# A change to a kernel

A Trainium2 kernel in Tile for eight cores. Each change is traced through the code before it is run; then its result is given, and at the end why.

## The inputs

From the reference program:

~~~python
kernel_name = 'mk_conv_preact_d2_conv_nchw512_6dc32e'
_drawn_inputs = setup_float32
def setup_float32(seed: int = 0):
    np.random.seed(seed)
    _w = jnp.asarray
    def _rec_inputs():
        import jax
        import jax.numpy as jnp
        _gk = jax.random.key(0)
        x = -9.26e-05 + 0.9999 * jax.random.normal(jax.random.fold_in(_gk, 1), (32, 512, 48, 48), jnp.float32)
        return x
    x = _rec_inputs()
    def _L0_conv_setup():
        import jax, jax.numpy as jnp
        import numpy as np
        K = 3
        M = 4
        key = jax.random.key(0)
        ks = jax.random.split(key, 10)
        N, C, H, W = (32, 512, 48, 48)
        Cm = C // M
        P = 512
        sc = 0.05
        x = jax.random.normal(ks[0], (N, C, H, W), jnp.float32)
        Wc = jax.random.normal(ks[1], (Cm, C), jnp.float32) * sc
        bc = jax.random.normal(ks[2], (Cm,), jnp.float32) * sc
        Wkk = jax.random.normal(ks[3], (K * K,), jnp.float32) * sc
        bkk = jax.random.normal(ks[4], (K * K,), jnp.float32) * sc
        Wck = jax.random.normal(ks[5], (Cm, 2), jnp.float32) * sc
        bck = jax.random.normal(ks[6], (Cm,), jnp.float32) * sc
        b_ad = jax.random.normal(ks[7], (Cm,), jnp.float32) * sc
        Wf = jax.random.normal(ks[8], (P, Cm), jnp.float32) * sc
        bf = jax.random.normal(ks[9], (P,), jnp.float32) * sc
        return {'x': x, 'Wc': Wc, 'bc': bc, 'Wkk': Wkk, 'bkk': bkk, 'Wck': Wck, 'bck': bck, 'b_ad': b_ad, 'Wf': Wf, 'bf': bf}
    _L0_conv_all = _L0_conv_setup()
    _L0_conv_in = {k: v for k, v in _L0_conv_all.items() if k in ('Wc', 'bc', 'Wkk', 'bkk', 'Wck', 'bck', 'b_ad', 'Wf', 'bf', )}
    del _L0_conv_all
    def _L1_conv_setup():
        import jax, jax.numpy as jnp
        import numpy as np
        key = jax.random.key(0)
        k1, k2 = jax.random.split(key)
        B, Cin, Cout, K, H, W = (32, 16, 16, 3, 256, 256)
        x = jax.random.normal(k1, (1, B * Cin, H, W), dtype=jnp.float32)
        kernels = jax.random.normal(k2, (B * Cout, Cin, K, K), dtype=jnp.float32)
        return {'x': x, 'kernels': kernels, 'batch_size': B}
    _L1_conv_all = _L1_conv_setup()
    _L1_conv_in = {k: v for k, v in _L1_conv_all.items() if k in ('kernels', )}
    del _L1_conv_all
    return {
        "x": x,
        "L0_conv_Wc": _L0_conv_in["Wc"],
        "L0_conv_bc": _L0_conv_in["bc"],
        "L0_conv_Wkk": _L0_conv_in["Wkk"],
        "L0_conv_bkk": _L0_conv_in["bkk"],
        "L0_conv_Wck": _L0_conv_in["Wck"],
        "L0_conv_bck": _L0_conv_in["bck"],
        "L0_conv_b_ad": _L0_conv_in["b_ad"],
        "L0_conv_Wf": _L0_conv_in["Wf"],
        "L0_conv_bf": _L0_conv_in["bf"],
        "L1_conv_kernels": _L1_conv_in["kernels"],
    }
def setup_float32(seed=0):
    import zlib
    import numpy as np
    out = dict(_drawn_inputs(seed))
    spreads = {}
    factors = {'L0_conv_bc': 8.0,
     'L0_conv_Wkk': 64.0,
     'L0_conv_bkk': 27.782,
     'L0_conv_b_ad': 44.279,
     'L0_conv_bf': 24.515}
    for name, (base, spread) in spreads.items():
        noise = np.random.default_rng([zlib.crc32(name.encode()), seed]).standard_normal(out[name].shape)
        drawn = base * np.exp(spread * noise) if base else spread * noise
        out[name] = jnp.asarray(drawn.astype(out[name].dtype))
    for name, factor in factors.items():
        out[name] = (out[name] * factor).astype(out[name].dtype)
    return out
def setup_inputs():
    return {k: jnp.asarray(v).astype(jnp.bfloat16) for k, v in setup_float32(0).items()}
~~~

## The kernel

This version passes the check below.

~~~python
import concourse.bass as bass
import concourse.tile as tile
from concourse import mybir
from concourse.libnrt import (
    PhysicalAddress,
    get_dma_mask_from_physical,
    logical_to_physical_core_id,
)
BF = mybir.dt.bfloat16
F32 = mybir.dt.float32
ALU = mybir.AluOpType
ACT = mybir.ActivationFunctionType
AX = mybir.AxisListType
ENG = mybir.EngineType
NS = 4
NB = 4
HW = 2304
CH = [(0, 10), (10, 10), (20, 10), (30, 10), (40, 8)]
TAPS = [(-1, -1), (-1, 0), (-1, 1), (0, -1), (0, 1), (1, -1), (1, 0), (1, 1), (0, 0)]
def input_shard_spec():
    return {"x": (("core_a", "core_b", "hbm"), None, None, None)}
def _select(nc, t, pattern, conds, base_val):
    nc.gpsimd.memset(t, base_val)
    for base, mult, steps in conds:
        nc.gpsimd.affine_select(t, t, [[s, n] for s, n in zip(steps, pattern)], ALU.is_ge, 0.0, base=base,
                                channel_multiplier=mult)
def kernel(tc, ins, outs):
    nc = tc.nc
    out = outs[0]
    x = ins["x"]
    from contextlib import ExitStack
    with ExitStack() as es:
        wp = es.enter_context(tc.sbuf_pool(name="wts", bufs=1))
        xp = es.enter_context(tc.sbuf_pool(name="xp", bufs=1))
        sp = es.enter_context(tc.sbuf_pool(name="work", bufs=1))
        st = es.enter_context(tc.sbuf_pool(name="stat", bufs=2))
        rp = es.enter_context(tc.sbuf_pool(name="recv", bufs=1))
        su = es.enter_context(tc.sbuf_pool(name="setup", bufs=1))
        psA = es.enter_context(tc.psum_pool(name="psA", bufs=2))
        psL = es.enter_context(tc.psum_pool(name="psL", bufs=4))
        psS = es.enter_context(tc.psum_pool(name="psS", bufs=2))
        slots = [[rp.tile([128, HW], BF, name=f"slot{c}_{i}") for i in range(2)] for c in range(1, 8)]
        _compute(tc, nc, ins, x, wp, xp, sp, st, su, psA, psL, psS, out, slots)
def _compute(tc, nc, ins, x, wp, xp, sp, st, su, psA, psL, psS, out, slots, exchange=True):
        X = [[xp.tile([128, HW], BF, name=f"X{s}_{b}") for b in range(NB)] for s in range(NS)]
        def load(s):
            for b in range(NB):
                nc.sync.dma_start(X[s][b][:], x[s, b * 128:(b + 1) * 128].rearrange("c h w -> c (h w)"))
        load(0)
        wc_sb = su.tile([128, 512], BF, name="wc_sb")
        nc.sync.dma_start(wc_sb[:], ins["L0_conv_Wc"][:, :])
        k_sb = su.tile([128, 4, 144], BF, name="k_sb")
        nc.sync.dma_start(k_sb[:], ins["L1_conv_kernels"].rearrange("(b p) i k l -> p b (i k l)", p=128))
        wf_sb = su.tile([128, 4, 128], BF, name="wf_sb")
        nc.sync.dma_start(wf_sb[:], ins["L0_conv_Wf"].rearrange("(b p) c -> p b c", p=128))
        vr = wp.tile([6, 128], BF, name="vr")
        nc.sync.dma_start(vr[0:1, :], ins["L0_conv_bc"][:].unsqueeze(0))
        nc.sync.dma_start(vr[1:2, :], ins["L0_conv_b_ad"][:].unsqueeze(0))
        nc.sync.dma_start(vr[2:6, :], ins["L0_conv_bf"].rearrange("(b p) -> b p", p=128))
        for s in range(1, NS):
            load(s)
        ones_f = wp.tile([128, 1], F32, name="ones_f")
        nc.vector.memset(ones_f[:], 1.0)
        warm = wp.tile([128, 1], F32, name="warm")
        nc.scalar.activation(warm[:], ones_f[:], ACT.Abs_reciprocal_sqrt)
        eps = wp.tile([128, 1], F32, name="eps")
        nc.vector.memset(eps[:], 1e-5)
        identb = wp.tile([128, 128], BF, name="identb")
        _select(nc, identb[:], [128], [(0, 1, [-1]), (0, -1, [1])], 1.0)
        lr = su.tile([1, 2, 9], BF, name="lr")
        nc.gpsimd.dma_start(lr[:, 0, :], ins["L0_conv_Wkk"][:].unsqueeze(0))
        nc.gpsimd.dma_start(lr[:, 1, :], ins["L0_conv_bkk"][:].unsqueeze(0))
        wr = su.tile([1, 384], BF, name="wr")
        nc.gpsimd.dma_start(wr[:, 0:256], ins["L0_conv_Wck"].rearrange("o j -> (o j)").unsqueeze(0))
        nc.gpsimd.dma_start(wr[:, 256:384], ins["L0_conv_bck"][:].unsqueeze(0))
        G16 = wp.tile([128, 8, 16], F32, name="G16")
        _select(nc, G16[:], [8, 16], [(0, 1, [-16, 0]), (15, -1, [16, 0])], 1.0 / 16.0)
        Gn = wp.tile([128, 128], F32, name="Gn")
        nc.gpsimd.tensor_scalar(Gn[:], G16[:].rearrange("p a b -> p (a b)"), 1.0 / 2304.0, None, op0=ALU.mult)
        bd = wp.tile([128, 4, 16], BF, name="bd")
        bd2 = su.tile([128, 4, 16], BF, name="bd2")
        nc.gpsimd.tensor_scalar(bd2[:], G16[:, 4:8, :], 16.0, None, op0=ALU.mult)
        nc.gpsimd.tensor_scalar(bd[:], G16[:, 0:4, :], 16.0, None, op0=ALU.mult)
        nc.gpsimd.tensor_tensor(bd[:], bd[:], bd2[:], ALU.add)
        s64 = wp.tile([128, 64], BF, name="s64")
        nc.gpsimd.tensor_tensor(s64[:], identb[:, 0:64], identb[:, 64:128], ALU.add)
        hm = wp.tile([128, 2], F32, name="hm")
        _select(nc, hm[:], [2], [(0, 1, [-64]), (63, -1, [64])], 1.0)
        ones_r = wp.tile([1, 16], BF, name="ones_r")
        nc.vector.memset(ones_r[:], 1.0)
        L = su.tile([1, 3, 9, 12], BF, name="L")
        nc.gpsimd.memset(L[:], 0.0)
        nc.gpsimd.memset(L[:, 1].rearrange("p t k -> p (t k)")[:, 1:108:13], 1.0)
        nc.gpsimd.memset(L[:, 2, :, 10:12], 1.0)
        nc.gpsimd.tensor_copy(L[:, 0, :, 0:1], lr[:, 0, :].unsqueeze(2))
        nc.gpsimd.tensor_copy(L[:, 0, :, 10:12], lr[:, 1, :].unsqueeze(2).broadcast_to([1, 9, 2]))
        W3 = su.tile([1, 3, 128], BF, name="W3")
        nc.gpsimd.tensor_copy(W3[:, 0:2, :], wr[:, 0:256].rearrange("p (o j) -> p j o", j=2))
        nc.gpsimd.tensor_copy(W3[:, 2, :], wr[:, 256:384])
        lom = wp.tile([12, 1], F32, name="lom")
        _select(nc, lom[:], [1], [(-11, 1, [0])], -1.0)
        fpad = [wp.tile([128, 50, 50], BF, name=f"fpad{i}") for i in range(2)]
        for f in fpad:
            nc.gpsimd.memset(f[:, 0:50:49, :], 0.0)
            nc.gpsimd.memset(f[:, 1:49, 0:50:49], 0.0)
        gsT = [wp.tile([12, 128], BF, name=f"gsT{i}") for i in range(2)]
        for g in gsT:
            nc.vector.memset(g[:], 1.0)
        vf = wp.tile([128, 6], F32, name="vf")
        bc, bad, bf = vf[:, 0:1], vf[:, 1:2], vf[:, 2:6]
        WcT = wp.tile([128, 4, 128], BF, name="WcT")
        WfT = wp.tile([128, 4, 128], BF, name="WfT")
        R = wp.tile([12, 9, 128], BF, name="R")
        L1W = wp.tile([128, 4, 9, 64], BF, name="L1W")
        KS = wp.tile([128, 4, 64], F32, name="KS")
        KS2 = wp.tile([128, 4, 2, 64], BF, name="KS2")
        def setup_w(which):
            if which == 0:
                pv = psS.tile([128, 6], BF, name="pv", tag="S")
                nc.tensor.transpose(pv[:], vr[:], identb[0:6, 0:6])
                nc.vector.tensor_copy(vf[:], pv[:])
            src, dst = ((wc_sb[:].rearrange("p (b c) -> p b c", b=4), WcT), (wf_sb[:], WfT))[which]
            pt = psA.tile([128, 4, 128], BF, name="pt", tag="A")
            for b in range(NB):
                nc.tensor.transpose(pt[:, b, :], src[:, b, :], identb[:])
            nc.scalar.copy(dst[:], pt[:])
        prs = []
        def setup_r_mm():
            Rh = st.tile([12, 9, 128], BF, name="Rh", tag="dW", bufs=1)
            for t in range(3):
                pr = psL.tile([12, 3, 128], F32, name="pr", tag="L")
                for u in range(3):
                    for j in range(3):
                        nc.tensor.matmul(pr[:, u, :], L[:, j, 3 * t + u, :], W3[:, j, :], start=j == 0, stop=j == 2)
                prs.append((pr, Rh))
        def setup_r_ev():
            for t in range(3):
                pr, Rh = prs[t]
                nc.scalar.copy(Rh[:, 3 * t:3 * t + 3, :], pr[:])
                nc.vector.scalar_tensor_tensor(R[:, 3 * t:3 * t + 3, :], Rh[:, 3 * t:3 * t + 3, :], lom[:], pr[:],
                                               ALU.mult, ALU.add)
        KE = sp.tile([128, 4, 9, 4, 16], BF, name="KE", tag="y")
        for b in range(NB):
            kv = k_sb[:, b, :].rearrange("p (i t) -> p t i", t=9)
            nc.gpsimd.tensor_copy(KE[:, b], kv.unsqueeze(2).broadcast_to([128, 9, 4, 16]))
        bdv = bd[:].rearrange("p g i -> p (g i)")
        order = [(dy + 1) * 3 + dx + 1 for (dy, dx) in TAPS]
        pas = {}
        def setup_l1_mm(b):
            pa = psL.tile([128, 8, 64], F32, name="pa", tag="L")
            pc = psS.tile([128, 64], F32, name="pc", tag="S")
            kv = KE[:, b].rearrange("p t g i -> p t (g i)")
            for t in range(9):
                for a in range(2):
                    dst = pc[64 * a:64 * a + 64, :] if t == 8 else pa[64 * a:64 * a + 64, t, :]
                    nc.tensor.matmul(dst, kv[:, order[t], :], identb[:, 64 * a:64 * a + 64], start=True, stop=True,
                                     tile_position=(0, 64 * a))
            pas[b] = (pa, pc)
        def setup_l1_ev(b):
            pa, pc = pas[b]
            nc.vector.tensor_tensor(L1W[:, b, 8, :], pc[:], bdv, ALU.mult)
            nc.vector.tensor_tensor(L1W[:, b, 0:8, :], pa[:], bdv.unsqueeze(1).broadcast_to([128, 8, 64]), ALU.mult)
            ks = KS[:, b, :]
            nc.gpsimd.tensor_tensor(ks, L1W[:, b, 0, :], L1W[:, b, 1, :], ALU.add)
            for t in range(2, 9):
                nc.gpsimd.tensor_tensor(ks, ks, L1W[:, b, t, :], ALU.add)
            for a in range(2):
                nc.gpsimd.tensor_scalar(KS2[:, b, a, :], ks, hm[:, a:a + 1], None, op0=ALU.mult)
        G16f = G16[:].rearrange("p a b -> p (a b)")
        class S:
            pass
        def stats0():
            c = S()
            c.sv = st.tile([128, 4, 12], F32, name="sv")
            nc.vector.memset(c.sv[:, :, 2:3], 0.0)
            pms = []
            prev = []
            for b in range(NB):
                xt = X[0][b]
                jk = sp.tile([128, HW], BF, name="jk0", tag="xpad", bufs=4)
                nc.scalar.activation(jk[:], xt[:], ACT.Square, scale=1.0 / 48.0, accum_out=c.sv[:, b, 1:2])
                pm = psL.tile([128, 128], F32, name="pm", tag="L")
                for q in range(18):
                    nc.tensor.matmul(pm[:], identb[:], xt[:, q * 128:(q + 1) * 128], start=q == 0, stop=q == 17)
                pms.append(pm[:])
                ops = [op for _, op in maxops(c, xt, b)]
                ops[0]()
                if prev:
                    prev.pop(0)()
                ops[1]()
                if prev:
                    prev.pop(0)()
                    mean(c, pms[b - 1], b - 1)
                    prev.pop(0)()
                prev = ops[2:]
            prev.pop(0)()
            mean(c, pms[3], 3)
            prev.pop(0)()
            prev.pop(0)()
            return c
        def mean_mm(c, s, b):
            if b == 0:
                c.pm = psS.tile([128, 4, 128], F32, name="pm4", tag="S")
            for q in range(18):
                nc.tensor.matmul(c.pm[:, b, :], identb[:], X[s][b][:, q * 128:(q + 1) * 128], start=q == 0,
                                 stop=q == 17)
        def mean(c, pm, b):
            jk2 = sp.tile([128, 128], BF, name="jk2", tag="jk2")
            nc.vector.tensor_scalar(jk2[:], pm, 1.0 / 2304.0, 0.0, op0=ALU.mult, op1=ALU.add,
                                    accum_out=c.sv[:, b, 0:1])
        def maxops(c, xt, b):
            src = xt[:].rearrange("p (a r w) -> p a (r w)", a=3, r=16)
            mx = sp.tile([128, 3, 384], BF, name="mx", bufs=2)
            def first():
                nc.vector.tensor_tensor(mx[:], src[:, :, 0:384], src[:, :, 384:768], ALU.max)
            def half(n):
                return lambda: nc.vector.tensor_tensor(mx[:, :, 0:n], mx[:, :, 0:n], mx[:, :, n:2 * n], ALU.max)
            def last():
                nc.vector.tensor_reduce(c.sv[:, b, 3:12], mx[:, :, 0:48].rearrange("p a (c w) -> p a c w", c=3),
                                        axis=AX.X, op=ALU.max)
            return [(0.67, first), (0.4, half(192)), (0.3, half(96)), (0.2, half(48)), (0.25, last)]
        def stats_tasks(s):
            c = S()
            c.sv = st.tile([128, 4, 12], F32, name="sv")
            dve, act = [], []
            for b in range(NB):
                xt = X[s][b]
                for k in range(2):
                    def square(xt=xt, b=b, k=k):
                        jk = sp.tile([128, 1152], BF, name="jk", tag="jk")
                        nc.scalar.activation(jk[:], xt[:, k * 1152:(k + 1) * 1152], ACT.Square, scale=1.0 / 48.0,
                                             accum_out=c.sv[:, b, 1 + k:2 + k])
                    act.append((1.1, square))
                box = []
                def start(xt=xt, b=b, box=box):
                    box.extend(op for _, op in maxops(c, xt, b))
                    box[0]()
                dve.append((0.67, start))
                for i, us in ((1, 0.4), (2, 0.3), (3, 0.2), (4, 0.25)):
                    dve.append((us, lambda i=i, box=box: box[i]()))
            return c, dve, act
        def norm(s, c, between=None):
            pg = psS.tile([128, 4, 3], F32, name="pg", tag="S")
            nc.tensor.matmul(pg[:], G16f, c.sv[:, :, 0:3], start=True, stop=True)
            if between:
                between()
            gm = st.tile([128, 4, 3], F32, name="gm")
            c.cv = st.tile([128, 4, 10], BF, name="cv")
            nc.vector.tensor_copy(gm[:], pg[:])
            nv = st.tile([128, 4], F32, name="nv")
            nc.vector.tensor_tensor(nv[:], gm[:, :, 0], gm[:, :, 0], ALU.mult)
            nc.vector.tensor_tensor(gm[:, :, 1], gm[:, :, 1], gm[:, :, 2], ALU.add)
            nc.vector.tensor_tensor(c.cv[:, :, 0], c.sv[:, :, 0], gm[:, :, 0], ALU.subtract)
            nc.vector.tensor_tensor(nv[:], nv[:], gm[:, :, 1], ALU.subtract)
            rstd = st.tile([128, 4], F32, name="rstd")
            nc.scalar.activation(rstd[:], nv[:], ACT.Abs_reciprocal_sqrt, scale=-1.0, bias=eps[:])
            nc.vector.tensor_tensor(c.cv[:, :, 1:10], c.sv[:, :, 3:12], gm[:, :, 0:1].broadcast_to([128, 4, 9]),
                                    ALU.subtract)
            c.nmb = st.tile([128, 2, 4], BF, name="nmb")
            nc.vector.tensor_scalar(c.nmb[:, 0, :], gm[:, :, 0], -1.0, None, op0=ALU.mult)
            c.Wcs = st.tile([128, 4, 128], BF, name="Wcs")
            for b in range(NB):
                nc.vector.tensor_scalar(c.Wcs[:, b, :], WcT[:, b, :], rstd[:, b:b + 1], None, op0=ALU.mult)
            nc.vector.scalar_tensor_tensor(c.nmb[:, 1, :], gm[:, :, 0], -1.0, c.nmb[:, 0, :], ALU.mult, ALU.subtract)
        def fbias(s, c):
            pf = psS.tile([128, 1], F32, name="pf", tag="S")
            for b in range(NB):
                for k in range(2):
                    nc.tensor.matmul(pf[:], c.Wcs[:, b, :], c.nmb[:, k, b:b + 1], start=(b == 0 and k == 0),
                                     stop=(b == NB - 1 and k == 1))
            c.fb = st.tile([128, 1], F32, name="fb")
            nc.vector.tensor_tensor(c.fb[:], pf[:], bc, ALU.add)
        def pooled(s, c):
            gT = gsT[s % 2]
            pq = psS.tile([128, 132], F32, name="pq", tag="S")
            for b in range(NB):
                nc.tensor.matmul(pq[0:10, 0:128], c.cv[:, b, :], c.Wcs[:, b, :], start=b == 0, stop=False)
            nc.tensor.matmul(pq[0:10, 0:128], ones_r[0:1, 0:10], vr[0:1, :], start=False, stop=True)
            nc.scalar.activation(gT[0:10, :], pq[0:10, 0:128], ACT.Relu)
        def fconv_mm(s, c, ci):
            r0, nr = CH[ci]
            pA = psA.tile([128, nr, 48], F32, name="pA", tag="A")
            for b in range(NB):
                nc.tensor.matmul(pA[:], c.Wcs[:, b, :], X[s][b][:, r0 * 48:(r0 + nr) * 48], start=b == 0,
                                 stop=b == NB - 1)
            return pA
        def fconv_ev(s, c, ci, pA):
            r0, nr = CH[ci]
            nc.scalar.activation(fpad[s % 2][:, 1 + r0:1 + r0 + nr, 1:49], pA[:], ACT.Relu, bias=c.fb[:])
        def dynw(s, c, t):
            if t == 0:
                c.dW = st.tile([128, 9, 128], BF, name="dW", tag="dW", bufs=1)
            pd = psL.tile([128, 3, 128], F32, name="pd", tag="L")
            nc.tensor.matmul(pd[:], gsT[s % 2][:], R[:, 3 * t:3 * t + 3, :], start=True, stop=True)
            nc.vector.tensor_scalar(c.dW[:, 3 * t:3 * t + 3, :], pd[:], 0.0, None, op0=ALU.max)
        SQ = (((0, 20), (20, 20), (40, 8)), ((0, 30), (30, 18)))
        def f1(s, c, b, i):
            r0, nr = CH[i]
            pX = psL.tile([128, nr, 48], F32, name="pX", tag="L")
            nc.tensor.matmul(pX[:], WfT[:, b, :], c.y[:, r0:r0 + nr, :], start=True, stop=True)
            nc.vector.scalar_tensor_tensor(
                c.xpad[b][:, 1 + r0:1 + r0 + nr, 1:49], pX[:], bf[:, b:b + 1],
                X[s][b][:, r0 * 48:(r0 + nr) * 48].rearrange("p (r w) -> p r w", w=48),
                ALU.add, ALU.add, accum_out=c.s1[b][:, i:i + 1])
        def sq(s, c, b, j):
            r0, nr = SQ[b > 0][j]
            jk = sp.tile([128, nr, 48], BF, name="jk3", tag="jk")
            nc.scalar.activation(jk[:], c.xpad[b][:, 1 + r0:1 + r0 + nr, 1:49], ACT.Square,
                                 accum_out=c.s1[b][:, 5 + j:6 + j])
        def dyn_mm(s, c, i):
            r0, nr = CH[i]
            fp = fpad[s % 2]
            pA = psA.tile([128, nr, 48], F32, name="pY", tag="A")
            for t in range(9):
                dy, dx = t // 3, t % 3
                nc.tensor.matmul(pA[:], c.dW[:, t, :], fp[:, r0 + dy:r0 + dy + nr, dx:dx + 48], start=t == 0,
                                 stop=t == 8)
            nc.scalar.activation(c.y[:, r0:r0 + nr, :], pA[:], ACT.Identity, bias=bad)
        def norm1_a(s, c, b):
            s1 = c.s1[b]
            pg1 = psS.tile([128, 8], F32, name="pg1", tag="S")
            e = 5 + len(SQ[b > 0])
            nc.tensor.matmul(pg1[:, 0:e], Gn[:], s1[:, 0:e], start=True, stop=True)
            m1 = st.tile([128, 2], F32, name="m1")
            nc.vector.reduce_sum(m1[:, 0:1], pg1[:, 0:5], axis=AX.X)
            nc.vector.reduce_sum(m1[:, 1:2], pg1[:, 5:e], axis=AX.X)
            nv1 = st.tile([128, 1], F32, name="nv1")
            nc.vector.scalar_tensor_tensor(nv1[:], m1[:, 0:1], m1[:, 0:1], m1[:, 1:2], ALU.mult, ALU.subtract)
            r1 = st.tile([128, 1], F32, name="r1")
            nc.scalar.activation(r1[:], nv1[:], ACT.Abs_reciprocal_sqrt, scale=-1.0, bias=eps[:])
            xpad = c.xpad[b]
            nc.scalar.activation(xpad[:, 0:50:49, :], m1[:, 0:1].unsqueeze(2).broadcast_to([128, 2, 50]), ACT.Copy)
            nc.scalar.activation(xpad[:, 1:49, 0:50:49], m1[:, 0:1].unsqueeze(2).broadcast_to([128, 48, 2]), ACT.Copy)
            c.n1[b] = (m1, r1)
        def norm1_b(s, c, b):
            m1, r1 = c.n1[b]
            KW = st.tile([128, 9, 64], BF, name="KW")
            nc.vector.tensor_scalar(KW[:, 0:8, :], L1W[:, b, 0:8, :], r1[:], None, op0=ALU.mult)
            nc.vector.scalar_tensor_tensor(KW[:, 8, :], L1W[:, b, 8, :], r1[:], s64[:], ALU.mult, ALU.add)
            nc.vector.scalar_tensor_tensor(m1[:, 0:1], m1[:, 0:1], -1.0, r1[:], ALU.mult, ALU.mult)
            mr = st.tile([128, 2], BF, name="mr")
            nc.vector.tensor_copy(mr[:, 0:1], m1[:, 0:1])
            nc.vector.tensor_tensor(mr[:, 1:2], m1[:, 0:1], mr[:, 0:1], ALU.subtract)
            c.kw[b] = (KW, mr)
        def conv1(s, c, b, hooks):
            xpad = c.xpad[b]
            KW, mr = c.kw[b]
            nb1 = st.tile([128, 2], F32, name="nb1")
            for k in range(3):
                pl = [psL.tile([128, 8, 48], F32, name=f"pl{a}", tag="L") for a in range(2)]
                for t, (dy, dx) in enumerate(TAPS):
                    for a in range(2):
                        for h in range(2):
                            r0 = 24 * h + 8 * k + 1 + dy
                            nc.tensor.matmul(
                                pl[a][64 * h:64 * h + 64], KW[64 * a:64 * a + 64, t, :],
                                xpad[64 * a:64 * a + 64, r0:r0 + 8, 1 + dx:49 + dx],
                                start=t == 0, stop=t == 8, tile_position=(64 * a, 64 * h))
                if k == 0:
                    pbz = psS.tile([128, 2], F32, name="pbz", tag="S")
                    for a in range(2):
                        for h in range(2):
                            for j in range(2):
                                nc.tensor.matmul(pbz[64 * h:64 * h + 64, a:a + 1], KS2[:, b, a, :], mr[:, j:j + 1],
                                                 start=j == 0, stop=j == 1, tile_position=(0, 64 * h))
                    nc.vector.tensor_copy(nb1[:], pbz[:])
                for a in range(2):
                    o = X[s][b][:, a * 1152 + k * 384:a * 1152 + (k + 1) * 384].rearrange("p (r w) -> p r w", w=48)
                    if (a + k) % 2 == 0 and (b % 2 or k):
                        nc.vector.tensor_scalar(o, pl[a][:], nb1[:, a:a + 1], None, op0=ALU.add)
                    else:
                        nc.scalar.activation(o, pl[a][:], ACT.Identity, bias=nb1[:, a:a + 1])
                hooks[k]()
        class Background:
            def __init__(self):
                self.q = ([], [])
                self.owed = [0.0, 0.0]
            def fill(self, dve, act):
                self.q = (dve, act)
                self.owed = [0.0, 0.0]
            def __call__(self, *us):
                for i in range(2):
                    self.owed[i] += us[i]
                    while self.q[i] and self.owed[i] > 0:
                        t, op = self.q[i].pop(0)
                        self.owed[i] -= t
                        op()
        bg = Background()
        with tc.manual_schedule(engines={ENG.PE, ENG.DVE, ENG.Activation}):
            c = stats0()
            setup_w(0)
            setup_l1_mm(0)
            setup_l1_ev(0)
            def gap():
                setup_r_mm()
                setup_l1_mm(1)
            norm(0, c, gap)
            for s in range(NS):
                n = None
                if s + 1 < NS:
                    n, dve, act = stats_tasks(s + 1)
                    bg.fill(dve, act)
                p0 = fconv_mm(s, c, 0)
                fbias(s, c)
                if s == 0:
                    setup_r_ev()
                    setup_l1_ev(1)
                fconv_ev(s, c, 0, p0)
                p1 = fconv_mm(s, c, 1)
                pooled(s, c)
                fconv_ev(s, c, 1, p1)
                for i in range(2, 5):
                    p = fconv_mm(s, c, i)
                    if s == 0 and i == 3:
                        setup_w(1)
                    dynw(s, c, i - 2)
                    fconv_ev(s, c, i, p)
                    if s > 0:
                        bg(0.7, 0.5)
                for i in range(5):
                    if i == 0:
                        if s == 0:
                            for b in range(2, 4):
                                setup_l1_mm(b)
                                setup_l1_ev(b)
                        c.y = sp.tile([128, 48, 48], BF, name="y", tag="y")
                        c.xpad = [sp.tile([128, 50, 50], BF, name="xpad", tag="xpad", bufs=4) for b in range(NB)]
                        c.s1 = [st.tile([128, 8], F32, name="s1", bufs=5) for b in range(NB)]
                        c.n1, c.kw = {}, {}
                    dyn_mm(s, c, i)
                    if i >= 1:
                        for b in range(2):
                            f1(s, c, b, i - 1)
                    if i in (2, 4):
                        sq(s, c, 0, i // 2 - 1)
                    if s > 0 or i < 3:
                        bg(0.7, 0.9 if i < 3 else 0)
                if n:
                    mean_mm(n, s + 1, 0)
                    mean_mm(n, s + 1, 1)
                f1(s, c, 0, 4)
                sq(s, c, 0, 2)
                f1(s, c, 1, 4)
                f1(s, c, 2, 0)
                if n:
                    mean_mm(n, s + 1, 2)
                norm1_a(s, c, 0)
                f1(s, c, 2, 1)
                sq(s, c, 1, 0)
                sq(s, c, 1, 1)
                if n:
                    mean_mm(n, s + 1, 3)
                norm1_b(s, c, 0)
                if n:
                    for b in range(NB):
                        mean(n, n.pm[:, b, :], b)
                def nothing():
                    pass
                def h00():
                    f1(s, c, 2, 2)
                    f1(s, c, 2, 3)
                def h01():
                    norm1_a(s, c, 1)
                    f1(s, c, 2, 4)
                    sq(s, c, 2, 0)
                    sq(s, c, 2, 1)
                def h02():
                    norm1_b(s, c, 1)
                    f1(s, c, 3, 0)
                    bg(0, 0.6)
                def h10():
                    f1(s, c, 3, 1)
                    f1(s, c, 3, 2)
                    bg(0, 0.6)
                def h11():
                    norm1_a(s, c, 2)
                    f1(s, c, 3, 3)
                    bg(0, 0.6)
                def h12():
                    norm1_b(s, c, 2)
                    f1(s, c, 3, 4)
                    sq(s, c, 3, 0)
                    sq(s, c, 3, 1)
                def h20():
                    bg(0.9, 1.1)
                def h21():
                    norm1_a(s, c, 3)
                    bg(0.7, 1.1)
                def h22():
                    norm1_b(s, c, 3)
                    bg(0.7, 1.1)
                def h30():
                    bg(99, 99)
                def h31():
                    if n:
                        norm(s + 1, n)
                conv1(s, c, 0, (h00, h01, h02))
                conv1(s, c, 1, (h10, h11, h12))
                conv1(s, c, 2, (h20, h21, h22))
                conv1(s, c, 3, (h30, h31, nothing))
                c = n
        if not exchange:
            return
        def store(n, b, t):
            for h in range(2):
                dst = out[n, b * 128:(b + 1) * 128].rearrange("(a c) r w -> c a (r w)", a=2)[:, :, h * 1152:(h + 1) * 1152]
                nc.sync.dma_start(dst, t[64 * h:64 * h + 64, :].rearrange("p (a j) -> p a j", a=2))
        allslots = [t[:] for pair in slots for t in pair]
        with tc.collective(replica_groups=[list(range(8))], sems=16, shared_outs=allslots) as cc:
            arr, credit = cc.sems[0:14], cc.sems[14:16]
            for arm in tc.SwitchCoreId([ENG.Pool, ENG.SP], n=512):
                rank = arm.logical % 8
                base = arm.logical - rank
                def addr(r):
                    phys = logical_to_physical_core_id(base + r, arm.node_id_4)
                    return PhysicalAddress.from_phys(phys, node_id=arm.node_id_4)
                me = addr(rank)
                if rank == 0:
                  with tc.manual_schedule(engines={ENG.Pool, ENG.SP}):
                    for i in range(NS * NB):
                        s, b = divmod(i, NB)
                        store(s, b, X[s][b])
                        for c in range(1, 8):
                            pa = addr(c)
                            slot = slots[c - 1][i % 2]
                            inc = bin(get_dma_mask_from_physical(pa.phys, me.phys)).count("1")
                            cc.wait_inc(arr[(c - 1) * 2 + i % 2], inc, acquire=[slot[:]])
                            store(c * NS + s, b, slot)
                            if i + 2 < NS * NB:
                                cc.remote_sem_update(credit[i % 2], pid=pa.pnc, routing_id=pa.rid,
                                                     dma_engine_mask=get_dma_mask_from_physical(me.phys, pa.phys),
                                                     release=[slot[:]])
                else:
                    z = addr(0)
                    mask = get_dma_mask_from_physical(me.phys, z.phys)
                    back = bin(get_dma_mask_from_physical(z.phys, me.phys)).count("1")
                    for i in range(NS * NB):
                        s, b = divmod(i, NB)
                        if i >= 2:
                            cc.wait_inc(credit[i % 2], back, block_collective=True)
                        cc.remote_dma(slots[rank - 1][i % 2][:], X[s][b][:], remote_sem=arr[(rank - 1) * 2 + i % 2],
                                      pid=z.pnc, routing_id=z.rid, dma_engine_mask=mask)
~~~

## The check

Each version is built for the chip and then run in the instruction-level simulator with its race detector on. The run must end, and the outputs must be finite and agree with the reference within bounds. A version can fail by a data race, a semaphore race, a deadlock, NaN or inf, wrong values, a read of memory that it has not written, or a refusal by the build. The simulator fills memory that was never written with NaN and refuses most reads of bytes that still belong to an earlier tile. Tile gives a tile its slot at its first write; tiles of one tag take their slots in the order in which the code first writes them, while other ready work may be reordered; a deadlock over slots is found when the kernel is built.

## Change 1, to the kernel above

~~~diff
--- before.py
+++ after.py
@@ -65,44 +65,48 @@
         nc.scalar.activation(warm[:], ones_f[:], ACT.Abs_reciprocal_sqrt)
         eps = wp.tile([128, 1], F32, name="eps")
         nc.vector.memset(eps[:], 1e-5)
+        ones_r = wp.tile([1, 16], BF, name="ones_r")
+        nc.vector.memset(ones_r[:], 1.0)
         identb = wp.tile([128, 128], BF, name="identb")
-        _select(nc, identb[:], [128], [(0, 1, [-1]), (0, -1, [1])], 1.0)
-        lr = su.tile([1, 2, 9], BF, name="lr")
-        nc.gpsimd.dma_start(lr[:, 0, :], ins["L0_conv_Wkk"][:].unsqueeze(0))
-        nc.gpsimd.dma_start(lr[:, 1, :], ins["L0_conv_bkk"][:].unsqueeze(0))
-        wr = su.tile([1, 384], BF, name="wr")
-        nc.gpsimd.dma_start(wr[:, 0:256], ins["L0_conv_Wck"].rearrange("o j -> (o j)").unsqueeze(0))
-        nc.gpsimd.dma_start(wr[:, 256:384], ins["L0_conv_bck"][:].unsqueeze(0))
         G16 = wp.tile([128, 8, 16], F32, name="G16")
-        _select(nc, G16[:], [8, 16], [(0, 1, [-16, 0]), (15, -1, [16, 0])], 1.0 / 16.0)
         Gn = wp.tile([128, 128], F32, name="Gn")
-        nc.gpsimd.tensor_scalar(Gn[:], G16[:].rearrange("p a b -> p (a b)"), 1.0 / 2304.0, None, op0=ALU.mult)
         bd = wp.tile([128, 4, 16], BF, name="bd")
         bd2 = su.tile([128, 4, 16], BF, name="bd2")
-        nc.gpsimd.tensor_scalar(bd2[:], G16[:, 4:8, :], 16.0, None, op0=ALU.mult)
-        nc.gpsimd.tensor_scalar(bd[:], G16[:, 0:4, :], 16.0, None, op0=ALU.mult)
-        nc.gpsimd.tensor_tensor(bd[:], bd[:], bd2[:], ALU.add)
         s64 = wp.tile([128, 64], BF, name="s64")
-        nc.gpsimd.tensor_tensor(s64[:], identb[:, 0:64], identb[:, 64:128], ALU.add)
         hm = wp.tile([128, 2], F32, name="hm")
-        _select(nc, hm[:], [2], [(0, 1, [-64]), (63, -1, [64])], 1.0)
-        ones_r = wp.tile([1, 16], BF, name="ones_r")
-        nc.vector.memset(ones_r[:], 1.0)
+        lr = su.tile([1, 2, 9], BF, name="lr")
+        wr = su.tile([1, 384], BF, name="wr")
         L = su.tile([1, 3, 9, 12], BF, name="L")
-        nc.gpsimd.memset(L[:], 0.0)
-        nc.gpsimd.memset(L[:, 1].rearrange("p t k -> p (t k)")[:, 1:108:13], 1.0)
-        nc.gpsimd.memset(L[:, 2, :, 10:12], 1.0)
-        nc.gpsimd.tensor_copy(L[:, 0, :, 0:1], lr[:, 0, :].unsqueeze(2))
-        nc.gpsimd.tensor_copy(L[:, 0, :, 10:12], lr[:, 1, :].unsqueeze(2).broadcast_to([1, 9, 2]))
         W3 = su.tile([1, 3, 128], BF, name="W3")
-        nc.gpsimd.tensor_copy(W3[:, 0:2, :], wr[:, 0:256].rearrange("p (o j) -> p j o", j=2))
-        nc.gpsimd.tensor_copy(W3[:, 2, :], wr[:, 256:384])
-        lom = wp.tile([12, 1], F32, name="lom")
-        _select(nc, lom[:], [1], [(-11, 1, [0])], -1.0)
-        fpad = [wp.tile([128, 50, 50], BF, name=f"fpad{i}") for i in range(2)]
-        for f in fpad:
-            nc.gpsimd.memset(f[:, 0:50:49, :], 0.0)
-            nc.gpsimd.memset(f[:, 1:49, 0:50:49], 0.0)
+        with tc.manual_schedule(engines={ENG.Pool}):
+            _select(nc, identb[:], [128], [(0, 1, [-1]), (0, -1, [1])], 1.0)
+            nc.gpsimd.dma_start(lr[:, 0, :], ins["L0_conv_Wkk"][:].unsqueeze(0))
+            nc.gpsimd.dma_start(lr[:, 1, :], ins["L0_conv_bkk"][:].unsqueeze(0))
+            nc.gpsimd.dma_start(wr[:, 0:256], ins["L0_conv_Wck"].rearrange("o j -> (o j)").unsqueeze(0))
+            nc.gpsimd.dma_start(wr[:, 256:384], ins["L0_conv_bck"][:].unsqueeze(0))
+            _select(nc, G16[:], [8, 16], [(0, 1, [-16, 0]), (15, -1, [16, 0])], 1.0 / 16.0)
+            nc.gpsimd.memset(L[:], 0.0)
+            nc.gpsimd.memset(L[:, 1].rearrange("p t k -> p (t k)")[:, 1:108:13], 1.0)
+            nc.gpsimd.memset(L[:, 2, :, 11:12], 1.0)
+            nc.gpsimd.tensor_copy(L[:, 0, :, 0:1], lr[:, 0, :].unsqueeze(2))
+            nc.gpsimd.tensor_copy(L[:, 0, :, 10:11], lr[:, 1, :].unsqueeze(2))
+            nc.gpsimd.tensor_copy(W3[:, 0:2, :], wr[:, 0:256].rearrange("p (o j) -> p j o", j=2))
+            nc.gpsimd.tensor_copy(W3[:, 2, :], wr[:, 256:384])
+            nc.gpsimd.tensor_scalar(bd2[:], G16[:, 4:8, :], 16.0, None, op0=ALU.mult)
+            nc.gpsimd.tensor_scalar(bd[:], G16[:, 0:4, :], 16.0, None, op0=ALU.mult)
+            nc.gpsimd.tensor_tensor(bd[:], bd[:], bd2[:], ALU.add)
+            fpad = [wp.tile([128, 50, 50], BF, name=f"fpad{i}") for i in range(2)]
+            nc.gpsimd.memset(fpad[0][:, 0:50:49, :], 0.0)
+            nc.gpsimd.memset(fpad[0][:, 1:49, 0:50:49], 0.0)
+            KE = sp.tile([128, 4, 9, 4, 16], BF, name="KE", tag="y")
+            for b in range(NB):
+                kv = k_sb[:, b, :].rearrange("p (i t) -> p t i", t=9)
+                nc.gpsimd.tensor_copy(KE[:, b], kv.unsqueeze(2).broadcast_to([128, 9, 4, 16]))
+            nc.gpsimd.tensor_tensor(s64[:], identb[:, 0:64], identb[:, 64:128], ALU.add)
+            nc.gpsimd.tensor_scalar(Gn[:], G16[:].rearrange("p a b -> p (a b)"), 1.0 / 2304.0, None, op0=ALU.mult)
+            _select(nc, hm[:], [2], [(0, 1, [-64]), (63, -1, [64])], 1.0)
+            nc.gpsimd.memset(fpad[1][:, 0:50:49, :], 0.0)
+            nc.gpsimd.memset(fpad[1][:, 1:49, 0:50:49], 0.0)
         gsT = [wp.tile([12, 128], BF, name=f"gsT{i}") for i in range(2)]
         for g in gsT:
             nc.vector.memset(g[:], 1.0)
@@ -126,23 +130,19 @@
             nc.scalar.copy(dst[:], pt[:])
         prs = []
         def setup_r_mm():
-            Rh = st.tile([12, 9, 128], BF, name="Rh", tag="dW", bufs=1)
             for t in range(3):
                 pr = psL.tile([12, 3, 128], F32, name="pr", tag="L")
                 for u in range(3):
                     for j in range(3):
                         nc.tensor.matmul(pr[:, u, :], L[:, j, 3 * t + u, :], W3[:, j, :], start=j == 0, stop=j == 2)
-                prs.append((pr, Rh))
+                prs.append(pr)
         def setup_r_ev():
             for t in range(3):
-                pr, Rh = prs[t]
-                nc.scalar.copy(Rh[:, 3 * t:3 * t + 3, :], pr[:])
-                nc.vector.scalar_tensor_tensor(R[:, 3 * t:3 * t + 3, :], Rh[:, 3 * t:3 * t + 3, :], lom[:], pr[:],
-                                               ALU.mult, ALU.add)
-        KE = sp.tile([128, 4, 9, 4, 16], BF, name="KE", tag="y")
-        for b in range(NB):
-            kv = k_sb[:, b, :].rearrange("p (i t) -> p t i", t=9)
-            nc.gpsimd.tensor_copy(KE[:, b], kv.unsqueeze(2).broadcast_to([128, 9, 4, 16]))
+                nc.scalar.copy(R[:, 3 * t:3 * t + 3, :], prs[t][:])
+        def keep_warm(n):
+            pw = psA.tile([128, 512], F32, name="pw", tag="A")
+            for _ in range(n):
+                nc.tensor.matmul(pw[:, 0:128], identb[:], identb[:], start=True, stop=True)
         bdv = bd[:].rearrange("p g i -> p (g i)")
         order = [(dy + 1) * 3 + dx + 1 for (dy, dx) in TAPS]
         pas = {}
@@ -174,15 +174,16 @@
             c.sv = st.tile([128, 4, 12], F32, name="sv")
             nc.vector.memset(c.sv[:, :, 2:3], 0.0)
             pms = []
+            pm4 = psS.tile([128, 4, 128], F32, name="pm0", tag="S")
             prev = []
             for b in range(NB):
                 xt = X[0][b]
                 jk = sp.tile([128, HW], BF, name="jk0", tag="xpad", bufs=4)
                 nc.scalar.activation(jk[:], xt[:], ACT.Square, scale=1.0 / 48.0, accum_out=c.sv[:, b, 1:2])
-                pm = psL.tile([128, 128], F32, name="pm", tag="L")
+                pm = pm4[:, b, :]
                 for q in range(18):
-                    nc.tensor.matmul(pm[:], identb[:], xt[:, q * 128:(q + 1) * 128], start=q == 0, stop=q == 17)
-                pms.append(pm[:])
+                    nc.tensor.matmul(pm, identb[:], xt[:, q * 128:(q + 1) * 128], start=q == 0, stop=q == 17)
+                pms.append(pm)
                 ops = [op for _, op in maxops(c, xt, b)]
                 ops[0]()
                 if prev:
@@ -219,7 +220,7 @@
                 nc.vector.tensor_reduce(c.sv[:, b, 3:12], mx[:, :, 0:48].rearrange("p a (c w) -> p a c w", c=3),
                                         axis=AX.X, op=ALU.max)
             return [(0.67, first), (0.4, half(192)), (0.3, half(96)), (0.2, half(48)), (0.25, last)]
-        def stats_tasks(s):
+        def stats_tasks(s, means):
             c = S()
             c.sv = st.tile([128, 4, 12], F32, name="sv")
             dve, act = [], []
@@ -238,6 +239,12 @@
                 dve.append((0.67, start))
                 for i, us in ((1, 0.4), (2, 0.3), (3, 0.2), (4, 0.25)):
                     dve.append((us, lambda i=i, box=box: box[i]()))
+                def dve_mean(xt=xt, b=b):
+                    jk2 = sp.tile([128, HW], BF, name="jk2", tag="jk2")
+                    nc.vector.tensor_scalar(jk2[:], xt[:], 1.0 / 2304.0, 0.0, op0=ALU.mult, op1=ALU.add,
+                                            accum_out=c.sv[:, b, 0:1])
+                if means:
+                    dve.append((1.27, dve_mean))
             return c, dve, act
         def norm(s, c, between=None):
             pg = psS.tile([128, 4, 3], F32, name="pg", tag="S")
@@ -386,119 +393,164 @@
                         self.owed[i] -= t
                         op()
         bg = Background()
+        def f_chunk(s, c, i):
+            p = fconv_mm(s, c, i)
+            if i == 0:
+                fbias(s, c)
+            fconv_ev(s, c, i, p)
+            if i == 1:
+                pooled(s, c)
         with tc.manual_schedule(engines={ENG.PE, ENG.DVE, ENG.Activation}):
             c = stats0()
+            setup_r_mm()
             setup_w(0)
-            setup_l1_mm(0)
-            setup_l1_ev(0)
             def gap():
-                setup_r_mm()
-                setup_l1_mm(1)
+                setup_l1_mm(0)
+                keep_warm(20)
             norm(0, c, gap)
+            setup_r_ev()
+            for i in range(5):
+                f_chunk(0, c, i)
+                if i >= 2:
+                    dynw(0, c, i - 2)
+                if i == 0:
+                    setup_l1_ev(0)
+                if 1 <= i <= 3:
+                    setup_l1_mm(i)
+                if i == 3:
+                    setup_w(1)
+            for b in range(1, 4):
+                setup_l1_ev(b)
+            n, dve, act = stats_tasks(1, False)
+            bg.fill(dve, act)
             for s in range(NS):
-                n = None
-                if s + 1 < NS:
-                    n, dve, act = stats_tasks(s + 1)
-                    bg.fill(dve, act)
-                p0 = fconv_mm(s, c, 0)
-                fbias(s, c)
-                if s == 0:
-                    setup_r_ev()
-                    setup_l1_ev(1)
-                fconv_ev(s, c, 0, p0)
-                p1 = fconv_mm(s, c, 1)
-                pooled(s, c)
-                fconv_ev(s, c, 1, p1)
-                for i in range(2, 5):
-                    p = fconv_mm(s, c, i)
-                    if s == 0 and i == 3:
-                        setup_w(1)
-                    dynw(s, c, i - 2)
-                    fconv_ev(s, c, i, p)
-                    if s > 0:
-                        bg(0.7, 0.5)
+                c.y = sp.tile([128, 48, 48], BF, name="y", tag="y")
+                c.xpad = [sp.tile([128, 50, 50], BF, name="xpad", tag="xpad", bufs=4) for b in range(NB)]
+                c.s1 = [st.tile([128, 8], F32, name="s1", bufs=5) for b in range(NB)]
+                c.n1, c.kw = {}, {}
                 for i in range(5):
-                    if i == 0:
-                        if s == 0:
-                            for b in range(2, 4):
-                                setup_l1_mm(b)
-                                setup_l1_ev(b)
-                        c.y = sp.tile([128, 48, 48], BF, name="y", tag="y")
-                        c.xpad = [sp.tile([128, 50, 50], BF, name="xpad", tag="xpad", bufs=4) for b in range(NB)]
-                        c.s1 = [st.tile([128, 8], F32, name="s1", bufs=5) for b in range(NB)]
-                        c.n1, c.kw = {}, {}
                     dyn_mm(s, c, i)
                     if i >= 1:
                         for b in range(2):
                             f1(s, c, b, i - 1)
                     if i in (2, 4):
                         sq(s, c, 0, i // 2 - 1)
-                    if s > 0 or i < 3:
-                        bg(0.7, 0.9 if i < 3 else 0)
-                if n:
-                    mean_mm(n, s + 1, 0)
-                    mean_mm(n, s + 1, 1)
+                    if s == 0:
+                        if i < 4:
+                            bg(0.8, 1.0 if i < 3 else 0)
+                    elif i < 2:
+                        bg(0.8, 0.6)
+                    elif i == 2:
+                        bg(99, 99)
+                    elif i == 3 and n:
+                        norm(s + 1, n)
+                later = n if s > 0 else None
+                if later:
+                    later.p = fconv_mm(s + 1, n, 0)
                 f1(s, c, 0, 4)
                 sq(s, c, 0, 2)
                 f1(s, c, 1, 4)
                 f1(s, c, 2, 0)
-                if n:
-                    mean_mm(n, s + 1, 2)
+                if later:
+                    fbias(s + 1, n)
+                    fconv_ev(s + 1, n, 0, later.p)
+                    p = fconv_mm(s + 1, n, 1)
+                    fconv_ev(s + 1, n, 1, p)
+                    p = fconv_mm(s + 1, n, 2)
+                elif n:
+                    mean_mm(n, s + 1, 0)
+                    mean_mm(n, s + 1, 1)
+                else:
+                    keep_warm(30)
                 norm1_a(s, c, 0)
                 f1(s, c, 2, 1)
                 sq(s, c, 1, 0)
                 sq(s, c, 1, 1)
-                if n:
+                if later:
+                    fconv_ev(s + 1, n, 2, p)
+                    f_chunk(s + 1, n, 3)
+                    f_chunk(s + 1, n, 4)
+                elif n:
+                    mean_mm(n, s + 1, 2)
                     mean_mm(n, s + 1, 3)
+                else:
+                    keep_warm(30)
                 norm1_b(s, c, 0)
-                if n:
+                if s == 0:
                     for b in range(NB):
                         mean(n, n.pm[:, b, :], b)
-                def nothing():
-                    pass
                 def h00():
+                    norm1_a(s, c, 1)
                     f1(s, c, 2, 2)
                     f1(s, c, 2, 3)
                 def h01():
-                    norm1_a(s, c, 1)
+                    norm1_b(s, c, 1)
                     f1(s, c, 2, 4)
                     sq(s, c, 2, 0)
                     sq(s, c, 2, 1)
                 def h02():
-                    norm1_b(s, c, 1)
                     f1(s, c, 3, 0)
-                    bg(0, 0.6)
+                    f1(s, c, 3, 1)
+                    if s == 0:
+                        bg(1.0, 0.6)
                 def h10():
-                    f1(s, c, 3, 1)
+                    norm1_a(s, c, 2)
                     f1(s, c, 3, 2)
-                    bg(0, 0.6)
+                    if s == 0:
+                        bg(1.0, 0.6)
                 def h11():
-                    norm1_a(s, c, 2)
+                    norm1_b(s, c, 2)
                     f1(s, c, 3, 3)
-                    bg(0, 0.6)
-                def h12():
-                    norm1_b(s, c, 2)
                     f1(s, c, 3, 4)
                     sq(s, c, 3, 0)
                     sq(s, c, 3, 1)
+                def h12():
+                    if s == 0:
+                        bg(99, 99)
+                    elif n:
+                        pooled(s + 1, n)
                 def h20():
-                    bg(0.9, 1.1)
+                    norm1_a(s, c, 3)
+                    if s == 0:
+                        norm(1, n)
+                    bg(0.6, 1.1)
                 def h21():
-                    norm1_a(s, c, 3)
-                    bg(0.7, 1.1)
+                    norm1_b(s, c, 3)
+                    if s == 0:
+                        f_chunk(1, n, 0)
+                    bg(1.3, 1.1)
                 def h22():
-                    norm1_b(s, c, 3)
-                    bg(0.7, 1.1)
+                    if s == 0:
+                        f_chunk(1, n, 1)
+                    if n:
+                        dynw(s + 1, n, 0)
+                    bg(1.3, 1.1)
                 def h30():
-                    bg(99, 99)
+                    if s == 0:
+                        f_chunk(1, n, 2)
+                    bg(2, 1.1)
                 def h31():
                     if n:
-                        norm(s + 1, n)
+                        dynw(s + 1, n, 1)
+                    if s == 0:
+                        f_chunk(1, n, 3)
+                    bg(1.6, 1.1)
+                def h32():
+                    if n:
+                        dynw(s + 1, n, 2)
+                    if s == 0:
+                        f_chunk(1, n, 4)
+                    bg(1.5, 1.1)
                 conv1(s, c, 0, (h00, h01, h02))
                 conv1(s, c, 1, (h10, h11, h12))
+                if s + 2 < NS:
+                    nn, dve, act = stats_tasks(s + 2, True)
+                    bg.fill(dve, act)
+                else:
+                    nn = None
                 conv1(s, c, 2, (h20, h21, h22))
-                conv1(s, c, 3, (h30, h31, nothing))
-                c = n
+                conv1(s, c, 3, (h30, h31, h32))
+                c, n = n, nn
         if not exchange:
             return
         def store(n, b, t):
~~~

### Trace

1. The diff, hunk by hunk.
 - Setup: `ones_r` moves up. Pool work goes into `manual_schedule(engines={ENG.Pool})`. `lom` is gone. L's columns 10 and 11 are filled separately. `KE` (tag "y") is built there.
 - `setup_r_mm`/`setup_r_ev`: `Rh` is gone and R is a plain copy. `keep_warm` is new, with tile `pw` in psA tag "A".
 - `stats0`: four `pm` tiles of tag "L" become slices of one `pm0` in psS tag "S".
 - `stats_tasks`: a `means` flag, and a full-width `jk2` [128, 2304] in tag "jk2".
 - Main body: the first image's front runs before the s loop, with `setup_l1_mm`/`setup_l1_ev` reordered. Later fronts move inside the preceding image. Hooks are rearranged, and `stats_tasks(s + 2, True)` is called inside.
 - The exchange and its semaphores are unchanged.

2. R arithmetic. Before, columns 10 and 11 both held bkk·Wck0 + bck, and `lom` (-1 at partition 11) made row 11 the rounding residue of row 10. Now `L[:, 0, :, 10:11]` holds bkk and `L[:, 2, :, 11:12]` holds 1, so row 10 is bkk·Wck0 and row 11 is bck. Both rows of `gsT` above 9 stay 1 from `nc.vector.memset(g[:], 1.0)`, because pooled writes only `gT[0:10, :]`. The sum is the same to bf16 rounding. Row 0 and the diagonal (flat 1 + 13t, column t + 1) are untouched. Closed.

3. Pool block. Does each reader follow its writer? `identb`, `G16`, `L`, `W3`, `bd`, `KE`, `s64`, `Gn`, `hm` and both fpads are each written under that name before the code that reads them. `lr` and `wr` are loaded before their copies. `bd2` is written before the add. No operand is in PSUM, which the Trainium skill forbids to GpSimd. Closed.

4. SBUF total, since `jk2` grows from 256 to 4608 bytes. Per partition, padded to 32:
 - wts: small tiles 1952, fpad 10048, gsT 512, vf 32, WcT + WfT 2048, R 2304, L1W 4608, KS + KS2 2048, in all 23552.
 - xp: 16 × 4608 = 73728. recv: 14 × 4608 = 64512.
 - setup: 1024 + 1152 + 1024 + 64 + 768 + 128 + 672 + 768 = 5600.
 - work: xpad 4 × 5024 = 20096, y 4608, jk 2880, jk2 4608, mx 4608, in all 36800.
 - stat: about 8096, with Wcs 2048, KW 2304 and dW 2304.
 
 The sum is 212288. The Trainium skill's SBUF page gives 224 − 16, about 208 KiB, on trn2. It fits by about 500 bytes.

5. `pm0`: four accumulation groups in one bank. Each group of 18 matmuls ends before the next `start`. By the Trainium skill's PSUM page, a first matmul clears bits and not data, so finished sums survive. The DVE `mean` reads of slice b−1 against PE writes of slice b share a bank, and Tile serializes a same-bank pair of two engines within a tensor. In code order, the writes of slice b precede mean(b−1), which waits for them; the writes of slice b+1 wait for that mean. No cycle, since mean needs nothing later from PE. Closed.

6. PSUM slots from `stats0` on. Pools: A 2, L 4, S 2, eight banks in all.
 - S: `pm0` takes s0 and is last read by mean(3). `pv` takes s1 and is read by the `vf` copy. `pg` takes s0. In `gap`, `pc`(0) takes s1 after `pv`.
 - L: `pr` three times, then `pa`(0) takes the fourth.
 - A: `pt`, then `pw`. `pw` is never read, so its release hangs only on PE's own matmuls.
 
 `gm` copies `pg`, and `setup_r_ev` frees the three `pr`. No wait here points to later code.

7. The new first loop, slots of S by trip.
 - i = 0: `pf` takes s0 and is freed by the `c.fb` add. `setup_l1_ev(0)` reads `pc`(0) and `pa`(0), freeing s1.
 - i = 1: `pooled` writes `pq`, freed by the ACT Relu. `setup_l1_mm(1)` writes `pc`(1), which takes the other slot.
 - i = 2: `dynw(0, c, 0)` uses L only. `setup_l1_mm(2)` writes `pc`(2), in the slot `pq` left.
 - i = 3: `dynw(0, c, 1)`, then `setup_l1_mm(3)` needs a slot for `pc`(3).
 
 Who has read `pc`(1) or `pc`(2) by then? Only `nc.vector.tensor_tensor(L1W[:, b, 8, :], pc[:], bdv, ALU.mult)` in `setup_l1_ev(b)` reads them. It stands in `for b in range(1, 4): setup_l1_ev(b)`, after the whole loop. Both S slots are therefore held.

8. Can DVE reach `setup_l1_ev(1)` without PE passing `pc`(3)? PE, DVE and Activation are all under `manual_schedule(engines={ENG.PE, ENG.DVE, ENG.Activation})`, so the printed order holds on each.
 - PE order: `pc`(3) matmuls (tap t == 8 of `setup_l1_mm(3)`), `setup_w(1)` transposes, fconv of i = 4, then the `pd` matmul of `dynw(0, c, 2)`.
 - DVE order: the evacuation of `dynw(0, c, 1)`, then `nc.vector.tensor_scalar(c.dW[...], pd[:], ...)` of `dynw(0, c, 2)`, then `setup_l1_ev(1)`.
 
 So `pc`(3) waits for `setup_l1_ev(1)`, which follows the DVE evacuation of `dynw(0, c, 2)`, which needs its PE matmul, which follows `pc`(3). The cycle closes. A spare bank cannot break it, since S has `bufs=2` and the three pools fill all eight banks.

9. Does the old code bear on this? There `setup_l1_mm(b)` and `setup_l1_ev(b)` came in adjacent pairs for b = 2 and 3, and `pc`(1) was read before `pooled`. At most one unread `pc` was held across other S tiles. The new loop holds two and asks for a third.

10. L in the same stretch: `pa`(1), `pa`(2) and `pa`(3) hold three slots, and one is left for each `pd` in turn. That is enough, so S alone jams.

11. Remaining places. `sv` with bufs=2: `stats_tasks(s + 2, True)` first writes its tile in hooks of conv1(2), after `norm(s + 1)` has read image s+1's tile; image s's tile is long read. `dW` with bufs=1: `dynw(s + 1, n, 0)` runs in h22, after the last `dyn_mm` of image s. `fpad` alternates by s % 2. In h20 at s = 0, `norm(1, n)` follows `bg(99, 99)` in h12, so the statistics are complete. No further fault appears.

12. Finding: the arithmetic, Pool block and SBUF total close. The S-slot cycle at `setup_l1_mm(3)` is certain on the fixed order of PE and DVE and comes before any output. The forecast is a deadlock over slots, found when the kernel is built.

Verdict before the run: it deadlocks (chance of passing: 4 in 100).

### Result

The version deadlocked.

~~~text
concourse.bass_interp.DeadlockException: Deadlock detected!
Tile pc_569 (needed by I-586, InstMatmult from kernel.py::156) is waiting for a slot of tag 'S' of pool 'psS' (bufs=2); all of that tag's slots are held by pc_510, pc_540.
If the tiles on a line above must be live at the same time, raise bufs= for their tag or give some of them another tag.
Core 0, ins I-587, InstMatmult from kernel.py::156 deadlocked waiting for instruction I-586, InstMatmult from kernel.py::156 to start in instruction I-587
Core 0, ins I-589, InstMatmult from kernel.py::129 deadlocked waiting for instruction I-587, InstMatmult from kernel.py::156 to start in instruction I-589
Core 0, ins I-590, InstMatmult from kernel.py::129 deadlocked waiting for instruction I-589, InstMatmult from kernel.py::129 to start in instruction I-590
Core 0, ins I-591, InstMatmult from kernel.py::129 deadlocked waiting for instruction I-590, InstMatmult from kernel.py::129 to start in instruction I-591
Core 0, ins I-593, InstTensorCopy from kernel.py::130 deadlocked waiting for instruction I-589, InstMatmult from kernel.py::129 to complete in instruction I-593
Core 0, ins I-593, InstTensorCopy from kernel.py::130 deadlocked waiting for instruction I-591, InstMatmult from kernels/t
~~~

## Trying a fix

Steps 7 and 8 found this fault: `pc_569` is `pc`(3), wanted by I-586 (line 156), and holders `pc_510` and `pc_540` are `pc`(1) and `pc`(2) in `psS` (bufs=2). A repair can evacuate `pc`(1) before the third request; moving the reads into the loop needs no spare bank.

~~~diff
--- before.py
+++ after.py
@@ -414,4 +414,5 @@
                 if i >= 2:
                     dynw(0, c, i - 2)
+                    setup_l1_ev(i - 1)
                 if i == 0:
                     setup_l1_ev(0)
@@ -420,6 +421,4 @@
                 if i == 3:
                     setup_w(1)
-            for b in range(1, 4):
-                setup_l1_ev(b)
             n, dve, act = stats_tasks(1, False)
             bg.fill(dve, act)
~~~

Trips 2, 3 and 4 now read `pc`(1), `pc`(2) and `pc`(3), each written one trip earlier, so `pc`(3) waits only for a DVE read from trip 2. `psL` holds less than before. All four `L1W` slices still precede `norm1_b`. What may still be hidden is the SBUF total, about 500 bytes under the limit, or a later slot wait; walking the S, L, A, `dW` and `KW` slots through the hooks shows none. Chance of passing: 87 in 100.

The patched version passed the check.

The run confirms that the slot cycle is gone and shows no second fault; the patched version was not run on a chip. The patch cures the fault: reading `pc`(1) to `pc`(3) inside the loop frees each slot in time. It gives up the batch of evacuations after the front loop, and DVE now does that work one slice per trip, after the `dynw` evacuation of trips 2, 3 and 4. The rest of the change stays, none of its hunks tested alone.

## Why change 1 failed

The deciding rule is in the code and the message: a slot stays held until its tile's last reader, and two slots cannot hold three live tiles. Under a manual schedule no listed engine may bring that reader forward. Before the change, `setup_l1_ev(b)` stood directly after `setup_l1_mm(b)` for b = 0, 2 and 3, and `pc`(1) was read before `pooled`, so a slot always came free.

On a chip. The build stops while the instructions are being ordered, so no program exists and nothing reaches a chip.

The trace in hindsight. The forecast was right, and by the real cause: steps 7 and 8 decide the case, and the message bears them out.

Step 9 holds as well. In the kernel before the change, `pc`(1) was written in `gap` and, of the later S tiles, stayed unread across `pf` only.

The patched version leaves the rest of the change as it was, so its pass agrees with what steps 2 to 5 and 11 conclude, under the simulator and without testing any of them alone. It does not test step 10, because the patch frees the `pa` tiles that step 10 counts as held; that step rests on its count.

To carry over. When a change moves the readers of a tagged tile, in PSUM or in SBUF, behind code that writes further tiles of that tag, count the unread tiles of the tag at each first write against `bufs`. Where they fill it, follow the engine orders to the first release; on the engines that a manual schedule lists these orders are the printed ones.
